# A change to a kernel

A Trainium2 kernel in raw Bass for eight cores. Each change is traced through the code before it is run; then its result is given, and at the end why.

## The inputs

From the reference program:

~~~python
kernel_name = 'mk_seq_preln_d1_jaxref_1024_809a32'
def setup_inputs(seed: int = 0):
    np.random.seed(seed)
    _w = jnp.asarray
    def _L0_attn_setup():
        import jax, jax.numpy as jnp
        import numpy as np
        B, T, D, H = (2, 2048, 1024, 16)
        Dh = D // H
        def _rope(q, k):
            t = q.shape[2]
            dh = q.shape[3]
            inv_freq = 1.0 / 10000.0 ** (jnp.arange(0, dh, 2, dtype=jnp.float32) / dh)
            pos = jnp.arange(t, dtype=jnp.float32)
            freqs = pos[:, None] * inv_freq[None, :]
            sin = jnp.sin(freqs)[None, None]
            cos = jnp.cos(freqs)[None, None]
            def rot(x):
                xe, xo = (x[..., ::2], x[..., 1::2])
                re = xe * cos - xo * sin
                ro = xe * sin + xo * cos
                return jnp.stack([re, ro], axis=-1).reshape(x.shape)
            return (rot(q), rot(k))
        key = jax.random.key(seed)
        k1, k2, k3 = jax.random.split(key, 3)
        s = 1.0 / np.sqrt(D)
        return {'x': jax.random.normal(k1, (B, T, D), dtype=jnp.float32), 'w_qkv': jax.random.normal(k2, (3 * D, D), dtype=jnp.float32) * s, 'b_qkv': jnp.zeros((3 * D,), dtype=jnp.float32), 'w_out': jax.random.normal(k3, (D, D), dtype=jnp.float32) * s, 'b_out': jnp.zeros((D,), dtype=jnp.float32)}
    _L0_attn_in = _L0_attn_setup()
    def _L0_ffn_setup():
        import jax, jax.numpy as jnp
        import numpy as np
        OUT_FEATURES = 512
        IN_FEATURES = 512
        def _unfold_tt(G1, G2):
            W = jnp.einsum('abcd,cefg->abefdg', G1, G2)
            return W.reshape(OUT_FEATURES, IN_FEATURES)
        key = jax.random.key(seed)
        ks = jax.random.split(key, 5)
        std = np.sqrt(2.0 / IN_FEATURES).astype(np.float32)
        x = jax.random.normal(ks[0], (8, 4096, 2 * IN_FEATURES), dtype=jnp.float32)
        G1_R = jax.random.uniform(ks[1], (1, 32, 4, 32), jnp.float32, -std, std)
        G2_R = jax.random.uniform(ks[2], (4, 16, 1, 16), jnp.float32, -std, std)
        G1_I = jax.random.uniform(ks[3], (1, 32, 4, 32), jnp.float32, -std, std)
        G2_I = jax.random.uniform(ks[4], (4, 16, 1, 16), jnp.float32, -std, std)
        bias_real = jnp.zeros((OUT_FEATURES,), jnp.float32)
        bias_imag = jnp.zeros((OUT_FEATURES,), jnp.float32)
        return {'x': x, 'G1_R': G1_R, 'G2_R': G2_R, 'G1_I': G1_I, 'G2_I': G2_I, 'bias_real': bias_real, 'bias_imag': bias_imag}
    _L0_ffn_in = _L0_ffn_setup()
    _d = {
        "L0_attn_x": _L0_attn_in["x"],
        "L0_attn_w_qkv": _L0_attn_in["w_qkv"],
        "L0_attn_b_qkv": _L0_attn_in["b_qkv"],
        "L0_attn_w_out": _L0_attn_in["w_out"],
        "L0_attn_b_out": _L0_attn_in["b_out"],
        "L0_ffn_G1_R": _L0_ffn_in["G1_R"],
        "L0_ffn_G2_R": _L0_ffn_in["G2_R"],
        "L0_ffn_G1_I": _L0_ffn_in["G1_I"],
        "L0_ffn_G2_I": _L0_ffn_in["G2_I"],
        "L0_ffn_bias_real": _L0_ffn_in["bias_real"],
        "L0_ffn_bias_imag": _L0_ffn_in["bias_imag"],
    }
    _x0 = _d["L0_attn_x"]
    _d["L0_attn_x"] = jax.random.normal(jax.random.fold_in(jax.random.key(seed), 1), (16, 2048, 1024), dtype=_x0.dtype)
    del _x0
    return _d
~~~

## The kernel

This version passes the check below. Parts that the changes do not touch are left out, as marked.

~~~python
import numpy as np
import contextlib
import ml_dtypes
import concourse.bass as bass
import concourse.mybir as mybir
from concourse.bass_utils import run_bass_kernel_spmd
F32 = mybir.dt.float32
BF16 = mybir.dt.bfloat16
AF = mybir.ActivationFunctionType
ALU = mybir.AluOpType
AX = mybir.AxisListType
NCORES = 8
D = 1024
DH = 64
NFREQ = 32
SPW = 512
EPS = 1e-5
MASKED = 30000.0
LAG = 4
NP, NPT, NX, NO, NH, NST = 3, 5, 3, 3, 2, 6
KR = 6
def _qk_perm():
    perm = np.zeros(2 * D, dtype=np.int64)
    r = 0
    for base in (0, D):
        for jb in range(4):
            for eo in (0, 1):
                for hm in range(4):
                    for i in range(NFREQ):
                        perm[r] = base + 64 * (4 * jb + hm) + 2 * i + eo
                        r += 1
    return perm
def _theta_tables(T):
    inv_freq = 1.0 / 10000.0 ** (np.arange(0, DH, 2, dtype=np.float64) / DH)
    pos = np.arange(T, dtype=np.float64)
    th = pos[None, :] * inv_freq[:, None]
    out = []
    for shift in (0.0, np.pi / 2):
        red = np.mod(th + shift + np.pi, 2 * np.pi) - np.pi
        hi = np.clip(red.astype(np.float32), -3.1415925, 3.1415925)
        out.append(np.tile(hi, (4, 1)))
    return out
def _host_consts(T):
    c = {}
    c["ident"] = np.eye(128, dtype=np.float32).astype(ml_dtypes.bfloat16)
    c["posmask"] = (np.triu(np.ones((128, 128), np.float32), k=1) * MASKED
                    ).astype(ml_dtypes.bfloat16)
    th = _theta_tables(T)
    c["th"] = np.stack([t.reshape(128, T // SPW, SPW) for t in th], axis=2
                       ).transpose(1, 0, 2, 3).copy()
    return c
def _beats(NB, TT):
    out = []
    for b in range(NB):
        for g in range(4):
            for tt in range(TT):
                nh = 4 if tt < 4 else 2 if tt < 8 else 1
                for h0 in range(0, 4, nh):
                    out.append((b, g, tt, h0, nh))
    return out
def _slot_parts(beat, i):
    b, g, tt, h0, nh = beat
    nk = 128 * (tt + 1)
    if nh == 4:
        return [(2 * i, 0, nk, 0), (2 * i + 1, 0, nk, SPW)]
    if nh == 2:
        return [(h0 + i, 0, nk, 0)]
    return [(h0, 0, 1024, 0)] if i == 0 else [(h0, 1024, nk - 1024, 0)]
NPRE = NX + NPT
NFIRST = 16
def _x_turn(n):
    return n if n < NX else n - NPT if n >= NPRE else None
def _x_before(n):
    r = _x_turn(n)
    if r is None or r < NX:
        return None
    return r - NX if r < 2 * NX else n - NX
class Plan:
    def __init__(self, NB, TT):
        self.NB, self.TT = NB, TT
        self.beats = beats = _beats(NB, TT)
        self.N = N = len(beats)
        self.first, self.last = {}, {}
        for k, (b, g, tt, h0, nh) in enumerate(beats):
            self.first.setdefault((b, g, tt), k)
            self.last[b, g, tt] = k
        self.EXP, self.JM = [], []
        self.SLOT, self.PREV = [], []
        ne = nj = at = 0
        user = [-1] * 6
        for bt in beats:
            nj += bt[4] == 1
            self.JM.append(nj)
            for i in range(2):
                parts = _slot_parts(bt, i)
                ne += len(parts)
                self.EXP.append(ne)
                need = -(-(parts[-1][3] + parts[-1][2]) // SPW)
                at = at if at + need <= 6 else 0
                self.SLOT.append(SPW * at)
                self.PREV.append(max(user[at:at + need]))
                user[at:at + need] = [len(self.SLOT) - 1] * need
                at += need
        self.place()
    def place(self):
        NB, TT, N, beats = self.NB, self.TT, self.N, self.beats
        jobs = []
        where = {}
        def job(key, nominal, deadline, cost, *needs):
            jobs.append((nominal, deadline, cost, key, needs))
        def start(s):
            return self.first[s // 4, s % 4, 0] if s < 4 * NB else N
        def span_jobs(s, sp, nq, nv, dq, dv):
            b, g = s // 4, s % 4
            x = [(("XT", b, t), 1.5) for t in range(4 * sp, 4 * sp + 4)]
            for m in "QK":
                u = 8 * s + 2 * sp + (m == "K")
# ... lines 118 to 128 left out
        for s in range(4 * NB):
            b, g = s // 4, s % 4
            s0, sn = start(s), start(s + 1)
            if s == 0:
                for t in range(4):
                    job(("XT", 0, t), -60, -50, 0.7)
                span_jobs(0, 0, -50, -50, -40, -40)
                for t in range(4, 8):
                    job(("XT", 0, t), -40, -30, 0.7)
                span_jobs(0, 1, -30, -2, -8, 2)
                for t in range(8, 12):
                    job(("XT", 0, t), -6, 2, 0.7)
            span_jobs(s, 2, s0, s0 + LAG + 2, s0 + 7, s0 + 13)
            if s == 0:
                for t in range(12, 16):
                    job(("XT", 0, t), 2, 10, 0.7)
                job(("BO", 0), 24, 40, 1.75)
                job(("BO", 1), 24, 40, 1.75)
# ... lines 147 to 150 left out
            if g == 3 and b + 1 < NB:
                for t in range(TT):
                    last = ("F", 8 * s + 2 * (t // 4) + 1, 1)
                    vlast = ("V", s, t // 4, 1)
                    nom = (s0 - 16, s0 - 10, s0 + 7, s0 + 15)[t // 4] + 1.5 * (t % 4)
                    job(("XT", b + 1, t), nom, nom + 8, 0.7,
                        (last, 0.5), (vlast, 0.5))
            if g == 3:
                for t in range(TT):
                    nom = self.last[b, 3, t] + LAG + 3
                    dl = self.first[b + 1, 0, t] + LAG - 1 if b + 1 < NB else N
                    for h in range(2):
                        job(("OP", b, t, h), nom, dl, 1.95,
                            *([(("OP", b, t, 0), 0)] if h else []))
                    job(("X2", b, t), nom + 2.5, dl + 4, 0.7, (("OP", b, t, 1), 3.0),
                        *([(("FF", b, t - 1, 1), 0.5)] if t else []))
                    for h in range(2):
                        job(("FF", b, t, h), nom + 3.5, dl + 6, 1.95, (("X2", b, t), 1.0),
                            *([(("FF", b, t, 0), 0)] if h else []))
        jobs.sort(key=lambda j: j[0])
# ... lines 171 to 178 left out
        def put(k, half, key):
            at.setdefault((k, half), []).append(len(self.fills))
            pos[key] = k + 0.5 * half
            self.fills.append(key)
        def eligible(key, needs, now):
            if any(n not in pos or pos[n] + lag > now for n, lag in needs):
                return False
            if key[0] in ("XT", "OP") and (key[0] == "XT" or key[3] == 0):
                n = len(self.xorder)
                old = _x_before(n)
                if old is not None and (free[old] is None or free[old] + 2.0 > now):
                    return False
            if key[0] in ("XT", "X2") and len(self.lorder) >= NH:
                return pos[self.lorder[-NH]] + 2.0 <= now and pos[self.lorder[-1]] + 0.5 <= now
            return True
        def placed(k, half, key):
            put(k, half, key)
            now = k + 0.5 * half
            if key[0] == "XT":
                self.xorder.append(key)
                free.append(now - 0.5)
# ... lines 200 to 202 left out
            if key[0] == "FF" and key[3] == 1:
                free[self.xorder.index(("OP",) + key[1:3])] = now + 2.5
            if key[0] in ("XT", "X2"):
                self.lorder.append(key[:3])
        span = []
# ... lines 208 to 212 left out
        for k in range(N + 80):
            tick += [tick[-1] + (span[k] if k < N else 3.0) / 2] * 1
            tick += [tick[-1] + (span[k] if k < N else 3.0) / 2] * 1
        def pace(h):
            todo = {}
            for nominal, deadline, cost, key, needs in left:
                todo[min(deadline, N + 20)] = todo.get(min(deadline, N + 20), 0.0) + cost
            rate = total = 0.0
            for d in sorted(todo):
                total += todo[d]
                d2 = int(2 * d)
                if d2 > h + 120:
                    break
                if d2 > h + 1:
                    rate = max(rate, total / (tick[d2] - tick[h]))
                else:
                    rate = 1.0
            return rate
        k = -64
        while left or k < N + LAG + 1:
            for half in range(2):
                now = k + 0.5 * half
                inside = 0 <= k < N
                if inside:
                    h = 2 * k + half
                    credit += 1.04 * pace(h) * (tick[h + 1] - tick[h])
                else:
                    credit += 1.6 if k < 0 else 2.0
                q = k - LAG
                if half == 0 and 0 <= q < N and (beats[q][4] != 1 or beats[q][3] % 2):
                    put(k, 0, ("PV", q))
                credit = min(credit, 2.0 if inside else 2.5)
                here = len(at.get((k, half), []))
                for turn in range(here, 2 if inside else 99):
                    ready = [j for j in left if j[0] <= now and eligible(j[3], j[4], now)]
                    late = sorted((j for j in ready if j[1] <= now), key=lambda j: j[1])
                    soon = sorted(ready, key=lambda j: (j[1], j[0]))
                    if inside and turn > here and not late:
                        break
                    found = late[0] if late else soon[0] if soon and credit > 0 else None
                    if found is None:
                        break
                    left.remove(found)
                    placed(k, half, found[3])
                    credit -= found[2]
            k += 1
            assert k < N + 200, left[:5]
        self.K0 = min(kk for kk, _ in at) - 6
        self.K1 = k + 8
        for b in range(1, NB):
            for t in range(TT):
                assert pos["OP", b - 1, t, 1] < self.first[b, 0, t] + LAG, (b, t)
        for s in range(4 * NB):
            for sp in range(4):
                k0 = self.first[s // 4, s % 4, 4 * sp]
                assert pos["F", 8 * s + 2 * sp + 1, 1] <= k0 - 4.5 or s + sp == 0, (s, sp)
                assert pos["V", s, sp, 1] < k0 + LAG, (s, sp)
        self.num = {key: j for j, key in enumerate(self.fills)}
        self.nth = {}
        count = {}
        kind = {"F": "qe", "V": "ve", "XT": "xt", "X2": "xt", "OP": "x2", "FF": "y",
                "PV": "n", "BO": "bo"}
        for key in self.fills:
            c = kind[key[0]]
            count[c] = count.get(c, 0) + 1
            self.nth[key] = count[c]
        self.pv_of = {}
        for key in self.fills:
            if key[0] == "PV":
                q = key[1]
                self.pv_of[q] = key
                if beats[q][4] == 1:
                    self.pv_of[q - 1] = key
        self.others()
    def others(self):
        self.dve, self.act, self.pool, self.sp = {}, {}, {}, {}
        pool, sp, st, rs, ln = [], [], [], [], []
        done = {}
        for (k, half), ns in sorted(self.at.items()):
            for j in ns:
                key = self.fills[j]
                p = k + 0.5 * half
                if key[0] in ("F", "V", "XT", "X2"):
                    self.act.setdefault((k, half), []).append(key)
                if key[0] == "PV" and self.beats[key[1]][4] == 1:
                    self.act.setdefault((k, half), []).append(key)
                if key[0] in ("OP", "FF", "PV", "BO"):
                    self.dve.setdefault((k, half), []).append(key)
                if key[0] == "XT":
                    n = self.xorder.index(key)
                    st.append((p - 3.5, ("ST",) + key[1:3]))
                    (pool if n >= NFIRST else sp).append((p - 6.5, ("LD", n)))
                if key[0] == "OP" and key[3] == 0:
                    n = self.xorder.index(key[:3])
                    pool.append((p - 2.5, ("LD", n)))
                if key[0] in ("XT", "X2"):
                    rs.append((p - 2.0, ("RS",) + key))
                    ln.append((p - 1.0, ("LN",) + key))
                    if key[0] == "XT":
                        done[self.xorder.index(key)] = p - 0.5
                if key[0] == "FF" and key[3] == 1:
                    pool.append((p + 1.3, ("OUT",) + key[1:3]))
                if key[0] == "F" and key[2] == 1:
                    pool.append((p + 1.0, ("ROPE", key[1])))
                if key[0] == "V" and key[2] == 3 and key[3] == 1 and key[1] + 1 < 4 * self.NB:
                    pool.append((max(p, self.pos["F", 8 * key[1] + 7, 1]) + 1.5,
                                 ("W", key[1] + 1)))
                if key[0] == "PV" and key[1] == self.last[self.beats[key[1]][:3]]:
                    sp.append((p + 1.4, ("ON", key[1])))
        for got, where in ((st, self.dve), (rs + ln, self.act)):
            for p, key in reversed(sorted(got, key=lambda e: e[0])):
                where.setdefault((int(np.floor(p)), int(2 * p) % 2), []).insert(0, key)
        for k in range(self.N):
            sp.append((k + 1.3, ("PT", k)))
        for c in range(8):
            pool.append((6 + 1.5 * c, ("WO", c)))
        pool.append((3, ("FFLD", 0)))
        for i in range(8):
            pool.append((28 + 6 * i, ("UN", i)))
        load = {}
        for p, key in pool + sp:
            if key[0] == "LD":
                load[key[1]] = p
        for p, key in pool:
            if key[0] == "OUT":
                done[self.xorder.index(("OP",) + key[1:])] = p + 1.2
        for n in range(len(self.xorder)):
            load[n] = max(load[n], done.get(_x_before(n), -999) + 0.01,
                          load.get(n - 1, -999) + 0.001)
        pool, sp = ([(load[key[1]] if key[0] == "LD" else p, key) for p, key in order]
                    for order in (pool, sp))
        pool.sort(key=lambda e: e[0])
        sp.sort(key=lambda e: e[0])
        self.pool_order = [key for _, key in pool]
        self.sp_order = [key for _, key in sp]
        lds = [key[1] for key in self.pool_order if key[0] == "LD"]
        assert lds == sorted(lds) and lds[0] == NFIRST
        assert all(key[0] == "XT" for key in self.xorder[:NFIRST])
        lns = [key[1:] for at in sorted(self.act) for key in self.act[at] if key[0] == "LN"]
        assert lns == self.lorder, [(a, b_) for a, b_ in zip(lns, self.lorder) if a != b_][:4]
        roots = [key[1:] for at in sorted(self.act) for key in self.act[at] if key[0] == "RS"]
        assert roots == self.lorder, [(a, b_) for a, b_ in zip(roots, self.lorder) if a != b_][:4]
def build_nc(NB, T):
    TT = T // 128
    NSP = T // SPW
    P = Plan(NB, TT)
    beats, N, EXP, JM = P.beats, P.N, P.EXP, P.JM
    fills, num, nth = P.fills, P.num, P.nth
    NSTEP = 4 * NB
    nc = bass.Bass("TRN2", target_bir_lowering=False,
                   dynamic_dma_scratch_size=16384)
    d_x = nc.dram_tensor("x", [NB, T, D], F32, kind="ExternalInput").ap()
    d_w = nc.dram_tensor("wg", [4, D, 768], F32, kind="ExternalInput").ap()
    d_bcols = nc.dram_tensor("bcols", [128, 16], F32, kind="ExternalInput").ap()
    d_bv = nc.dram_tensor("bvcol", [128, 8], F32, kind="ExternalInput").ap()
    d_woutT = nc.dram_tensor("woutT", [D, D], F32, kind="ExternalInput").ap()
    d_bout = nc.dram_tensor("bout", [1, D], F32, kind="ExternalInput").ap()
    d_gg = nc.dram_tensor("cores", [2, 128, 576], F32, kind="ExternalInput").ap()
    d_fb = nc.dram_tensor("fb", [1, 1024], F32, kind="ExternalInput").ap()
    d_c = {k: nc.dram_tensor(k, list(v.shape),
                             BF16 if v.dtype == ml_dtypes.bfloat16 else F32,
                             kind="ExternalInput").ap()
           for k, v in _host_consts(T).items()}
    d_y = nc.dram_tensor("y", [NB, T, D], F32, kind="ExternalOutput").ap()
    es = contextlib.ExitStack()
    def sem(name):
        return es.enter_context(nc.semaphore(name))
    def sb(name, shape, dt=F32):
        return es.enter_context(nc.sbuf_tensor(name, shape, dt))
    with es:
        ident = sb("identS", [128, 128], BF16)
        posmask = sb("maskS", [128, 128], BF16)
        sel = [sb(f"selS{i}", [128, 128], BF16) for i in range(2)]
        biasT = sb("biasT", [128, D], BF16)
        bcols = sb("bcolsS", [128, 16])
        bvcol = sb("bvcolS", [128, 8], BF16)
        mn = sb("mnS", [128, 32])
        fac = sb("facS", [128, 16])
        part = [sb(f"partS{i}", [128, 130]) for i in range(2)]
        rcp = sb("rcpS", [128, 16])
        eps = sb("epsS", [128, 1])
        lnst = [sb(f"lnS{i}", [128, 16]) for i in range(NST)]
        c4 = sb("c4", [128, T], BF16)
        s4 = sb("s4", [128, T], BF16)
        wo = sb("woS", [128, 8 * D], BF16)
        wt = [sb(f"wtS{i}", [128, 2048], BF16) for i in range(2)]
        xT = sb("xT", [128, 8 * T], BF16)
        oT = sb("oT", [128, 8 * T], BF16)
        qS = sb("qS", [128, 4 * 2 * SPW], BF16)
        kS = sb("kS", [128, KR * 2 * SPW], BF16)
        vS = sb("vS", [128, KR * 16 * 65], BF16)
        wS = sb("wS", [128, 8 * 768], BF16)
        pS = [sb(f"pS{i}", [128, T], BF16) for i in range(NP)]
        ptS = [sb(f"ptS{i}", [128, T], BF16) for i in range(NPT)]
        onS = [sb(f"onS{i}", [128, 256], BF16) for i in range(NO)]
        xr = [sb(f"xr{i}", [128, D]) for i in range(NX)]
        xh = [sb(f"xh{i}", [128, D], BF16) for i in range(NH)]
        def xbuf(n):
            r = _x_turn(n)
            return ptS[n - NX].ap().bitcast(F32) if r is None else xr[r % NX].ap()
        x2T = sb("x2T", [128, D + 512], BF16)
        eo_f = sb("eoF", [128, 2 * SPW])
        eo_t = sb("eoT", [128, 2 * SPW])
        stg = sb("stg", [128, 2 * SPW], BF16)
        oT32 = oT.ap().bitcast(F32)
        th = [oT32[:, 1024 * s:1024 * s + 1024] for s in range(NSP)]
        un_u = oT32[:, 6144:6656]
        un_v = oT32[:, 6656:6720]
        un_p = oT32[:, 6720:7232]
        un_a = oT32[:, 7232:7744]
        bo_f = oT32[0:1, 5120:6144]
        sc = es.enter_context(nc.psum_tensor("sc", [128, 3 * 1024], F32))
        gb = [es.enter_context(nc.psum_tensor(f"gb{i}", [128, SPW], F32)) for i in range(2)]
        s_c, s_b, s_w, s_wo, s_g, s_fl = map(sem, ("s_c", "s_b", "s_w", "s_wo", "s_g", "s_fl"))
        s_th = [sem(f"s_th{s}") for s in range(NSP)]
        s_xl = [sem(f"s_xl{i}") for i in range(NX)]
        s_xp = [sem(f"s_xp{i}") for i in range(NPT)]
        s_x = [sem(f"s_xf{i}") for i in range(NX)]
        s_set, s_trig, s_un, s_wt, s_bo = map(
            sem, ("s_set", "s_trig", "s_un", "s_wt", "s_bo"))
        s_s, s_fill = sem("s_s"), sem("s_fill")
        s_qe, s_ve, s_xt, s_n, s_x2, s_y = map(
            sem, ("s_qe", "s_ve", "s_xt", "s_n", "s_x2", "s_y"))
        s_min, s_m, s_exp, s_fac, s_part, s_sum, s_rc = map(
            sem, ("s_min", "s_m", "s_exp", "s_fac", "s_part", "s_sum", "s_rc"))
        s_pt = [sem(f"s_pt{i}") for i in range(NPT)]
        s_on = [sem(f"s_on{i}") for i in range(NO)]
        s_rm, s_rp, s_rs = map(sem, ("s_rm", "s_rp", "s_rs"))
        s_bn, s_st, s_ln, s_rstd, s_xh = map(sem, ("s_bn", "s_st", "s_ln", "s_rstd", "s_xh"))
        s_out = [sem(f"s_out{i}") for i in range(NX)]
        kinds = {"F": s_qe, "V": s_ve, "XT": s_xt, "X2": s_xt, "OP": s_x2, "FF": s_y,
                 "PV": s_n, "BO": s_bo}
        def released(j):
            return kinds[fills[j][0]], nth[fills[j]]
        def slot(sl):
            return P.SLOT[sl]
        def x_loaded(n):
            r = _x_turn(n)
            if r is None:
                return s_xp[n - NX], 16
            if n < NFIRST:
                return s_x[r % NX], 16 * (r // NX + 1)
            return s_xl[r % NX], 16 * (r // NX - (NFIRST - NPT - 1 - r % NX) // NX)
        def x_load(e, n):
            kind, b, tt = P.xorder[n]
            old = _x_before(n)
            if old is not None:
                okind, ob, ott = P.xorder[old]
                if okind == "XT":
                    e.wait_ge(s_xh, P.lorder.index((okind, ob, ott)) + 1)
                else:
                    e.wait_ge(s_out[_x_turn(old) % NX], store_of[old])
            e.dma_start(out=xbuf(n), in_=d_x[b, 128 * tt:128 * tt + 128, :]
                        ).then_inc(x_loaded(n)[0], 16)
        out_count = {}
        store_of = {}
        for key in P.pool_order:
            if key[0] == "OUT":
                n = P.xorder.index(("OP",) + key[1:])
                r = _x_turn(n) % NX
                out_count[r] = out_count.get(r, 0) + 1
                store_of[n] = 16 * out_count[r]
        def rows(b, g, tt):
            return TT * (4 * b + g) + tt
        def on_landed(e, q):
            for r in range(NO):
                n = len([i for i in range(q + 1) if i % NO == r])
                if n > 0:
                    e.wait_ge(s_on[r], 16 * n)
# ... lines 482 to 488 left out
        def last_fill(s, sp):
            return max([num["F", 8 * s + 2 * sp + 1, 1], num["V", s, sp, 1]])
        block = es.enter_context(nc.Block())
        @block.sync
        def _(e):
# ... lines 494 to 505 left out
            for key in P.sp_order:
# ... lines 507 to 509 left out
                elif key[0] == "PT":
# ... lines 511 to 515 left out
                    e.wait_ge(s_exp, EXP[2 * k + 1])
                    if k >= NPT:
                        e.wait_ge(s_fill, num[P.pv_of[k - NPT]] + 1)
                    e.dma_start_transpose(
                        out=ptS[k % NPT].ap()[:, 0:w].rearrange("p (c q) -> p c q", q=128),
                        in_=pS[k % NP].ap()[:, 0:w]).then_inc(s_pt[k % NPT], 16)
                else:
                    b, g, tt, h0, nh = beats[key[1]]
# ... lines 524 to 533 left out
                    e.dma_start_transpose(
                        out=oT3[:, 2 * g:2 * g + 2, 128 * tt:128 * tt + 128],
                        in_=onS[q % NO].ap()).then_inc(s_on[q % NO], 16)
        @block.tensor
        def _(e):
# ... lines 539 to 566 left out
            def project(j, bank, u, eo):
                s, sp, m = u // 8, u // 2 % 4, u % 2
                if eo == 0:
                    if m == 0 and sp == 0:
                        e.wait_ge(s_w, 128 * (s + 1))
                    e.wait_ge(s_xt, nth["XT", s // 4, 4 * sp + 3])
                c0 = 256 * m + 128 * eo
                for c in range(8):
                    mm = e.matmul(bank[0:128, 0:SPW], w3[:, c, c0:c0 + 128],
                                  xT3[:, c, SPW * sp:SPW * sp + SPW],
                                  start=(c == 0), stop=(c == 7))
                mm.then_inc(s_fill, 1)
            def project_v(j, bank, s, sp, half):
                e.wait_ge(s_w, 128 * (s + 1))
                e.wait_ge(s_xt, nth["XT", s // 4, 4 * sp + 3])
                for t in range(2):
                    tt = 4 * sp + 2 * half + t
                    for c in range(8):
                        mm = e.matmul(bank[0:128, 256 * t:256 * t + 256],
                                      xT3[:, c, 128 * tt:128 * tt + 128],
                                      w3[:, c, 512:768],
                                      start=(c == 0), stop=(c == 7))
                mm.then_inc(s_fill, 1)
            def turn(j, bank, key):
                n = P.lorder.index(key)
                e.wait_ge(s_xh, n + 1)
                if n == 0:
                    e.wait_ge(s_c, 48)
                for c in range(8):
                    mm = e.transpose(bank.ap().bitcast(BF16)[0:128, 128 * c:128 * c + 128],
                                     xh[n % NH].ap()[:, 128 * c:128 * c + 128],
                                     ident.ap())
                mm.then_inc(s_fill, 1)
            def values(j, bank, q):
# ... lines 601 to 606 left out
                for kq in sorted({kq for kq, _, _ in heads}):
                    e.wait_ge(s_pt[kq % NPT], 16 * (kq // NPT + 1))
                for n, (kq, h, c0) in enumerate(heads):
                    for c in range(tt + 1):
                        two = nh == 1
                        o = 65 * (2 * n + c // 8 if two else n)
                        mm = e.matmul(bank[0:128, o:o + 65],
                                      ptS[kq % NPT].ap()[:, 128 * (c0 + c):128 * (c0 + c) + 128],
                                      v4[:, (4 * s + c // 4) % KR, c % 4, h, :],
                                      start=(c % 8 == 0 if two else c == 0),
                                      stop=(c == tt or two and c == 7))
                mm.then_inc(s_fill, 1)
            def out_proj(j, bank, b, tt, half):
                if half == 0:
                    on_landed(e, rows(b, 3, tt))
                    e.wait_ge(s_bo, 2)
                for c in range(8):
                    e.matmul(bank[0:128, 0:SPW], oT3[:, c, 128 * tt:128 * tt + 128],
                             wo3[:, c, SPW * half:SPW * half + SPW],
                             start=(c == 0), stop=False)
                e.matmul(bank[0:128, 0:SPW], sel[0].ap(),
                         biasT.ap()[:, SPW * half:SPW * half + SPW],
                         start=False, stop=True).then_inc(s_fill, 1)
            def ffn(j, bank, b, tt, half):
                e.wait_ge(s_xt, nth["X2", b, tt])
                e.wait_ge(s_wt, 8)
                ws = (wt[0], wt[1]) if half == 0 else (wt[1], wt[0])
                for c in range(8):
                    x0 = 128 * c + (512 if c >= 4 and half == 0 else 0)
                    e.matmul(bank[0:128, 0:SPW], x2T.ap()[:, x0:x0 + 128],
                             ws[c // 4].ap()[:, SPW * (c % 4):SPW * (c % 4) + SPW],
                             start=(c == 0), stop=False)
                e.matmul(bank[0:128, 0:SPW], sel[1].ap(),
                         biasT.ap()[:, SPW * half:SPW * half + SPW],
                         start=False, stop=True).then_inc(s_fill, 1)
            def out_bias(j, bank, half):
                e.wait_ge(s_wo, 128)
                e.wait_ge(s_b, 32)
                for c in range(8):
                    mm = e.matmul(bank[0:1, 0:SPW], bvcol.ap()[:, c:c + 1],
                                  wo3[:, c, SPW * half:SPW * half + SPW],
                                  start=(c == 0), stop=(c == 7))
                mm.then_inc(s_fill, 1)
            def fill_half(k, half):
                for j in P.at.get((k, half), []):
# ... lines 652 to 657 left out
                    elif key[0] == "V":
                        project_v(j, bank, *key[1:])
                    elif key[0] in ("XT", "X2"):
                        turn(j, bank, key)
                    elif key[0] == "PV":
# ... lines 663 to 675 left out
        def _(e):
# ... lines 677 to 682 left out
                     ).then_inc(s_set, 1)
            e.wait_ge(s_set, 4)
            e.memset(sel[0].ap()[0:1, :], 1.0).then_inc(s_set, 1)
            e.memset(sel[1].ap()[32:33, :], 1.0).then_inc(s_set, 1)
            e.wait_ge(s_c, 48)
            e.tensor_scalar(bcols.ap()[:, 0:8], bcols.ap()[:, 0:8], -0.125, None,
                            ALU.mult).then_inc(s_set, 1)
            def minimum(k, i):
                b, g, tt, h0, nh = beats[k]
                sl = 2 * k + i
                m = mn.ap()[:, 8 * (k % 4):8 * (k % 4) + 8]
                e.wait_ge(s_s, sl + 1)
                parts = _slot_parts(beats[k], i)
                if len(parts) == 2:
                    w = parts[0][2]
                    src = sc[0:128, slot(sl):slot(sl) + 1024].rearrange(
                        "p (h f) -> p h f", h=2)[:, :, 0:w]
                    e.tensor_reduce(m[:, 2 * i:2 * i + 2], src, AX.X, ALU.min
                                    ).then_inc(s_min, 1)
                else:
                    w = parts[0][2]
                    e.tensor_reduce(m[:, i:i + 1], sc[0:128, slot(sl):slot(sl) + w],
                                    AX.X, ALU.min).then_inc(s_min, 1)
                if nh == 1 and i == 1:
                    e.wait_ge(s_min, sl + 1)
                    e.tensor_reduce(m[:, 2:3], m[:, 0:2], AX.X, ALU.min).then_inc(s_m, 1)
            def divide(key):
                nonlocal nrc, nsum
                b, g, tt, h0, nh = beats[key[1]]
                j, q = num[key], nth[key] - 1
                nh = max(nh, 2)
                first = 0 if nh == 4 else h0 // 2 * 2
                blk = rows(b, g, tt)
                two = beats[key[1]][4] == 1
                o = gb[j % 2][0:128, 0:65 * nh].rearrange("p (h w) -> p h w", h=nh)
                r = rcp.ap()[:, 4 * (q % 4):4 * (q % 4) + nh]
                if two:
                    nsum += 1
                    o = gb[j % 2][0:128, 0:260].rearrange("p (h n w) -> p h n w", h=2, n=2)[
                        :, :, 1, :]
                    e.wait_ge(s_part, 2 * nsum)
                    e.tensor_tensor(o, o, part[nsum % 2].ap().rearrange(
                        "p (h w) -> p h w", h=2), ALU.add).then_inc(s_sum, 1)
                    e.wait_ge(s_sum, nsum)
                else:
                    e.wait_ge(s_fill, j + 1)
                e.reciprocal(r.rearrange("p (h w) -> p h w", w=1), o[:, :, 64:65]
                             ).then_inc(s_rc, 1)
                nrc += 1
                if blk >= NO:
                    e.wait_ge(s_on[blk % NO], 16 * (blk // NO))
                e.wait_ge(s_rc, nrc)
                e.tensor_tensor(
                    onS[blk % NO].ap()[:, 64 * first:64 * (first + nh)].rearrange(
                        "p (h w) -> p h w", h=nh),
                    o[:, :, 0:64],
                    r.rearrange("p (h w) -> p h w", w=1).to_broadcast([128, nh, 64]),
                    ALU.mult).then_inc(s_n, 1)
            def statistics(key):
                nonlocal nbn
                n = P.lorder.index(key)
                xn = P.xorder.index(key if key[0] == "XT" else ("OP",) + key[1:])
                a = lnst[n % NST].ap()
                x = xbuf(xn)
                if key[0] == "XT":
                    e.wait_ge(*x_loaded(xn))
                else:
                    e.wait_ge(s_x2, nth["OP", key[1], key[2], 1])
                if n >= NST:
                    e.wait_ge(s_xh, n - NST + 1)
                for h in range(2):
                    e.bn_stats(a[:, 6 * h:6 * h + 6], x[:, 512 * h:512 * h + 512]
                               ).then_inc(s_bn, 1)
                    nbn += 1
                e.wait_ge(s_bn, nbn)
                e.bn_aggr(a[:, 12:14], a[:, 0:12].rearrange("p (c f) -> p c f", f=6)
                          ).then_inc(s_bn, 1)
                nbn += 1
                e.wait_ge(s_bn, nbn)
                e.tensor_scalar(a[:, 12:13], a[:, 12:13], -1.0, None, ALU.mult
                                ).then_inc(s_st, 1)
            def residual(key):
                j = num[key]
                b, tt, half = key[1:]
                xn = P.xorder.index(key[:3])
                x = xbuf(xn)[:, SPW * half:SPW * half + SPW]
                if half == 0:
                    e.wait_ge(*x_loaded(xn))
                e.wait_ge(s_fill, j + 1)
                e.tensor_tensor(x, x, gb[j % 2][0:128, 0:SPW], ALU.add).then_inc(s_x2, 1)
                if half == 1:
                    statistics(("X2", b, tt))
            def result(key):
                j = num[key]
                b, tt, half = key[1:]
                x = xbuf(P.xorder.index(("OP", b, tt)))[:, SPW * half:SPW * half + SPW]
                e.wait_ge(s_fill, j + 1)
                e.tensor_tensor(x, x, gb[j % 2][0:128, 0:SPW], ALU.add).then_inc(s_y, 1)
            def bias_row(key):
                j, half = num[key], key[1]
                e.wait_ge(s_fill, j + 1)
                e.wait_ge(s_g, 16)
                e.wait_ge(s_set, 7)
                e.tensor_tensor(biasT.ap()[0:1, SPW * half:SPW * half + SPW],
                                gb[j % 2][0:1, 0:SPW],
                                bo_f[:, SPW * half:SPW * half + SPW], ALU.add
                                ).then_inc(s_bo, 1)
            def between(k, half):
                for key in P.dve.get((k, half), []):
                    if key[0] == "PV":
                        divide(key)
                    elif key[0] == "ST":
                        statistics(("XT",) + key[1:])
                    elif key[0] == "OP":
                        residual(key)
                    elif key[0] == "FF":
                        result(key)
                    else:
                        bias_row(key)
            for k in range(P.K0, P.K1):
                for half in range(2):
                    if 0 <= k < N:
                        minimum(k, half)
                    between(k, half)
        @block.scalar
        def _(e):
            npart = 0
            def trig(s):
                e.wait_ge(s_th[s], 16)
                e.activation(out=s4.ap()[:, SPW * s:SPW * s + SPW], in_=th[s][:, 0:512],
                             func=AF.Sin).then_inc(s_trig, 1)
                e.activation(out=c4.ap()[:, SPW * s:SPW * s + SPW], in_=th[s][:, 512:1024],
                             func=AF.Sin).then_inc(s_trig, 1)
            def exponentials(k, i):
                b, g, tt, h0, nh = beats[k]
                sl = 2 * k + i
                m = mn.ap()[:, 8 * (k % 4):8 * (k % 4) + 8]
                if i == 0 and k >= NP:
                    e.wait_ge(s_pt[(k - NP) % NPT], 16 * ((k - NP) // NPT + 1))
                if nh == 1 and i == 1:
                    e.wait_ge(s_m, JM[k])
                else:
                    e.wait_ge(s_min, sl + 1)
                for h, k0, w, col in _slot_parts(beats[k], i):
                    at = k0 + (h - h0) * 128 * (tt + 1)
                    mc = 2 * i if nh == 1 else h - h0
                    e.activation(out=pS[k % NP].ap()[:, at:at + w],
                                 in_=sc[0:128, slot(sl) + col:slot(sl) + col + w],
                                 func=AF.Exp, scale=-1.0, bias=m[:, mc:mc + 1]
                                 ).then_inc(s_exp, 1)
                if nh == 1 and i == 1:
                    f = fac.ap()[:, k % 16:k % 16 + 1]
                    e.activation(out=f, in_=m[:, 0:1], func=AF.Exp, scale=-1.0,
                                 bias=m[:, 2:3]).then_inc(s_fac, 1)
            def rescale(key):
                nonlocal npart
                j, q = num[key], key[1]
                e.wait_ge(s_fac, JM[q])
                e.wait_ge(s_fill, j + 1)
                if npart >= 2:
                    e.wait_ge(s_sum, npart - 1)
                for n in range(2):
                    kq = q - 1 + n
                    e.activation(out=part[(npart + 1) % 2].ap()[:, 65 * n:65 * n + 65],
                                 in_=gb[j % 2][0:128, 130 * n:130 * n + 65], func=AF.Copy,
                                 scale=fac.ap()[:, kq % 16:kq % 16 + 1]).then_inc(s_part, 1)
                npart += 1
            def projected(key):
                j = num[key]
                u, eo = key[1:]
                g, m = u // 8 % 4, u % 2
                if (u, eo) == (2, 0):
                    for s in range(1, NSP):
                        trig(s)
                e.wait_ge(s_fill, j + 1)
                if u == 0 and eo == 0:
                    e.wait_ge(s_set, 7)
                if eo == 0 and u > 0:
                    e.wait_ge(s_rp, u)
                bc = 8 * m + 2 * g + eo
                e.activation(out=eo_f.ap()[:, SPW * eo:SPW * eo + SPW],
                             in_=gb[j % 2][0:128, 0:SPW], func=AF.Identity,
                             bias=bcols.ap()[:, bc:bc + 1],
                             scale=-0.125 if m == 0 else 1.0).then_inc(s_qe, 1)
            def valued(key):
                j = num[key]
                s, sp, half = key[1:]
                e.wait_ge(s_fill, j + 1)
                old = s - 1 if sp >= 2 else s - 2
                if old >= 0:
                    e.wait_ge(s_fill, num["PV", P.last[old // 4, old % 4, TT - 1]] + 1)
                e.activation(out=v4[:, (4 * s + sp) % KR, 2 * half:2 * half + 2, :, 0:64],
                             in_=gb[j % 2][0:128, 0:SPW].rearrange(
                                 "p (t h w) -> p t h w", t=2, h=4),
                             func=AF.Copy).then_inc(s_ve, 1)
            def turned(key):
                j = num[key]
                kind, b, tt = key
                src = gb[j % 2].ap().bitcast(BF16)[0:128, 0:1024].rearrange(
                    "p (c t) -> p c t", c=8)
                e.wait_ge(s_fill, j + 1)
                if kind == "XT":
                    e.activation(out=xT3[:, :, 128 * tt:128 * tt + 128], in_=src,
                                 func=AF.Copy).then_inc(s_xt, 1)
                else:
                    prev = P.lorder[:P.lorder.index(key)]
                    x2 = [p for p in prev if p[0] == "X2"]
                    if x2:
                        e.wait_ge(s_fill, num[("FF",) + x2[-1][1:] + (1,)] + 1)
# ... lines 892 to 896 left out
            def deviation(key):
                n = P.lorder.index(key)
                a = lnst[n % NST].ap()
                e.wait_ge(s_st, n + 1)
                e.activation(out=a[:, 14:15], in_=a[:, 13:14], func=AF.Ln, bias=eps.ap()
                             ).then_inc(s_ln, 1)
                e.wait_ge(s_ln, n + 1)
                e.activation(out=a[:, 14:15], in_=a[:, 14:15], func=AF.Exp, scale=-0.5
                             ).then_inc(s_rstd, 1)
                e.wait_ge(s_rstd, 2 * n + 1)
                e.activation(out=a[:, 15:16], in_=a[:, 12:13], func=AF.Copy,
                             scale=a[:, 14:15]).then_inc(s_rstd, 1)
            def normalise(key):
                n = P.lorder.index(key)
                xn = P.xorder.index(key if key[0] == "XT" else ("OP",) + key[1:])
                a = lnst[n % NST].ap()
                e.wait_ge(s_rstd, 2 * n + 2)
                if n >= NH:
                    e.wait_ge(s_fill, num[P.lorder[n - NH]] + 1)
                e.activation(out=xh[n % NH].ap(), in_=xbuf(xn), func=AF.Identity,
                             scale=a[:, 14:15], bias=a[:, 15:16]).then_inc(s_xh, 1)
            def between(k, half, early):
# ... lines 919 to 941 left out
        def _(e):
            nrm = nun = 0
            def load_w(s):
                if s > 0:
                    e.wait_ge(s_fill, last_fill(s - 1, 3) + 1)
                for c in range(8):
                    e.dma_start(out=w3[:, c, :], in_=d_w[s % 4, 128 * c:128 * c + 128, :]
                                ).then_inc(s_w, 16)
# ... lines 950 to 1013 left out
            for key in P.pool_order:
# ... lines 1015 to 1032 left out
                else:
# ... lines 1034 to 1036 left out
                    e.dma_start(out=d_y[b, 128 * tt:128 * tt + 128, :], in_=xbuf(n)
                                ).then_inc(s_out[_x_turn(n) % NX], 16)
            for r in range(NX):
                e.wait_ge(s_out[r], 16 * out_count[r])
    return nc
def kernel(L0_attn_x, L0_attn_w_qkv, L0_attn_b_qkv, L0_attn_w_out, L0_attn_b_out,
# ... lines 1043 to 1045 left out
    B, T, _ = x.shape
    NB = B // NCORES
# ... lines 1048 to 1069 left out
        cores.append(np.concatenate([u.reshape(128, 512), v.reshape(128, 64)], axis=1))
# ... lines 1071 to 1082 left out
~~~

## The check

Each version is built for the chip and then run in the instruction-level simulator with its race detector on. The run must end, and the outputs must be finite and agree with the reference within bounds. A version can fail by a data race, a semaphore race, a deadlock, NaN or inf, wrong values, a read of memory that it has not written, or a refusal by the build. The simulator fills memory that was never written with NaN and refuses most reads of bytes that still belong to an earlier tile.

## Change 1, to the kernel above

~~~diff
--- before.py
+++ after.py
@@ -17,7 +17,7 @@
 EPS = 1e-5
 MASKED = 30000.0
 LAG = 4
-NP, NPT, NX, NO, NH, NST = 3, 5, 3, 3, 2, 6
+NP, NPT, NX, NO, NH, NST = 3, 5, 4, 3, 2, 6
 KR = 6
 def _qk_perm():
     perm = np.zeros(2 * D, dtype=np.int64)
@@ -360,7 +360,7 @@
     fills, num, nth = P.fills, P.num, P.nth
     NSTEP = 4 * NB
     nc = bass.Bass("TRN2", target_bir_lowering=False,
-                   dynamic_dma_scratch_size=16384)
+                   dynamic_dma_scratch_size=8192)
     d_x = nc.dram_tensor("x", [NB, T, D], F32, kind="ExternalInput").ap()
     d_w = nc.dram_tensor("wg", [4, D, 768], F32, kind="ExternalInput").ap()
     d_bcols = nc.dram_tensor("bcols", [128, 16], F32, kind="ExternalInput").ap()
~~~

### Trace

1. The hunks.
- `NX` goes from 3 to 4: one more `xr` buffer, and one more semaphore in each of `s_xl`, `s_x` and `s_out`. `NPRE` becomes 9, `_x_turn`, `_x_before`, `xbuf` and `x_loaded` change, and so does the planned order.
- `dynamic_dma_scratch_size` goes from 16384 to 8192.

2. Does SBUF hold it? Bytes per partition, old list:
- Names from `identS` to `lnst` total 4836; `c4` and `s4` 8192; `wo` 16384; `wt` 8192; `xT` and `oT` 65536.
- `qS` 8192; `kS` 12288; `vS` 12480; `wS` 12288; `pS` 12288; `ptS` 20480; `onS` 1536.
- `xr` 12288; `xh` 4096; `x2T` 3072; `eo_f` and `eo_t` 8192; `stg` 2048.

The sum is 212388, against 229376 - 16384, about 212,800. The new sum is 216484, against 229376 - 8192, about 221,000, if the released carveout becomes allocatable. That leaves about 4,500 bytes, so the two hunks belong together.

3. Do the slot formulas survive four buffers? Loads 0..3 use turns 0..3, loads 4..8 use `ptS[n - NX]`, indices 0..4, and load 9 has turn 4, slot 0. `_x_before(9)` returns 4 - 4 = 0. Load 12 has turn 7 and returns 3. Load 13 has turn 8 and takes `n - NX` = 9, whose turn 4 is slot 0 as well. Load 40 has turn 35 and predecessor 36, turn 31; both are slot 3. Every reuse names the true last user.

4. Do the semaphore targets agree? Loads below 16 have turns 0..10: slots 0, 1 and 2 get three loads and slot 3 gets two. The first pool loads are turns 11, 12, 13 and 14. For turn 11 the formula gives 2 - (10 - 3)//4 = 1, so 16. Turn 12 gives 3 - 10//4 = 1, turn 13 gives 3 - 9//4 = 1, and turn 14 gives 3 - 8//4 = 1. Each `s_xl` starts at 16, and later turns in a slot add 16. The counts close.

5. Can two loads on one semaphore mix their increments? A reload waits `s_xh` or `s_out` for the old user. `normalise` follows `statistics`, which waited on `x_loaded`; for OP, `residual` waited before the store. The earlier 16 has therefore landed before the next load is issued, which answers the Trainium skill's DMA page warning about two flights on one semaphore.

6. Is the fourth buffer read or overwritten early? XT reads come from `bn_stats` and `normalise`; `s_xh` at index + 1 comes after both. An OP buffer is changed by `residual` and `result` and stored, and its reload waits on `s_out[_x_turn(old) % NX]` at `store_of[old]`, grouped by the same modulus. `store_of` is filled from `pool_order` before any block runs.

7. Can `out_count[r]` lack key 3 at the end? The final batch has 16 OP turns after its XTs, consecutive in `xorder`, so all four residues occur.

8. The `ptS` aliases move from loads 3..7 to 4..8. `PT` k overwrites `ptS[k]` once load 4 + k has been read. The wait for that would sit in lines left out before `e.wait_ge(s_exp, EXP[2 * k + 1])`; nothing is concluded from them. The alias index itself follows `NX`.

9. Does the new plan deadlock? `free[old] + 2.0 > now` now looks four uses back. For XT after XT, `self.lorder[-NH]` keeps pairs 2.0 apart, so the fourth previous is at least 4.0 earlier. Its LD bound, p_old - 0.5, is then at most p - 4.5, ahead of ST at p - 3.5. With three buffers the gap could be smaller. Where an XT follows an OP, FF is at least 4.5 earlier, so DVE issues `result` before ST. The lorder assertions hold because positions never fall, and rise by 0.5 after the first two.

10. Does first-16 order still hold? The sixteen batch 0 XTs have nominals up to 2, and OPs start after `last[0, 3, t]`, so `assert all(key[0] == "XT" ...` holds. The F, V and OP placement assertions depend on greedy choices not run here; more buffers only widen eligibility.

11. Is 8192 bytes of scratch enough? The Trainium skill's hang page says that too many descriptors for the Pool carveout can hang. Printed pool DMAs are 128 rows with contiguous runs: `d_w` rows of 768 and x rows of 1024, about 128 descriptors per side, spread over 16 engines. The unfold DMAs are left out, and the skill gives no smaller limit.

12. Forecast: it passes. The riskiest new access is the load into the fourth `xr` buffer, closed by `e.wait_ge(s_out[_x_turn(old) % NX], store_of[old])` and the `s_xh` wait. The remaining doubt is the halved scratch and the replanned order.

Verdict before the run: it passes the check (chance of passing: 73 in 100).

### Result

The version deadlocked.

~~~text
DeadlockException: Deadlock detected!
simulate(): machine quiescent with 5 timeline(s) still parked — deadlock:
  Core 0: DVE waits for PL, PL waits for ACT, ACT waits for DVE.
  Core 0: DVE is stuck at I-15562 (EventSemaphore, just before kernel.py:754): s_xl1 (Sem111) is 64 and must be >= 80. PL I-22645 (DMACopy, kernel.py:465) would add 16, but comes 16 instructions after I-22629, where PL is stuck; 7 more instructions would add to it.
  Core 0: PL is stuck at I-22629 (EventSemaphore, just before kernel.py:960): s_qe (Sem130) is 69 and must be >= 70. ACT I-19743 (Activation, kernel.py:863) would add 1, but comes 4 instructions after I-19739, where ACT is stuck; 58 more instructions would add to it.
  Core 0: ACT is stuck at I-19739 (EventSemaphore, just before kernel.py:829): s_m (Sem137) is 112 and must be >= 113. DVE I-15573 (TensorReduce, kernel.py:708) would add 1, but comes 11 instructions after I-15562, where DVE is stuck; 143 more instructions would add to it.
  Core 0: PE is stuck at I-6708 (EventSemaphore, just before kernel.py:585): s_qe (Sem130) is 69 and must be >= 70. ACT I-19743 (Activation, kernel.py:863) would add 1, but comes 4 instructions after I-19739, where ACT is stuck; 58 more instructions would add to it.
  Core 0: SP is stuck at I-674 (EventSemaphore, just before kernel.py:519): s_exp (Sem138) is 353 and must be >= 354. ACT I-19740 (Activation, kernel.py:829) would add 1, but comes 1 instruction after I-19739, where ACT is stuck; 414 more instructions would add to it.
~~~

## Trying a fix

DVE waits before `bn_stats`, so an XT's `statistics` wants load 34 (turn 29: 7 - 2 = 5, so 80). Pool's load sits behind a `ROPE` wanting `s_qe` 70, F (34, 1). ACT runs that F after beat 160's second exponential, wanting `s_m` 113 from DVE's `minimum` after the `ST`. The trace's step 9 checks `result` against ST, not Pool's queue. After an OP, `eligible` allows XT at FF + 4.5, hence ST at FF + 1.0, but `done` puts LD at FF + 1.3 + 1.2 + 0.01 = FF + 2.51. A likely placement is FF 159, ST 160, F 160.5, ROPE 161.5, LD 161.51. `NX` = 4 replanned into it. LD must follow OUT yet precede such a ROPE; dropping the 1.2 does so without replacing any fill.

~~~diff
--- before.py
+++ after.py
@@ -336,5 +336,5 @@
         for p, key in pool:
             if key[0] == "OUT":
-                done[self.xorder.index(("OP",) + key[1:])] = p + 1.2
+                done[self.xorder.index(("OP",) + key[1:])] = p
         for n in range(len(self.xorder)):
             load[n] = max(load[n], done.get(_x_before(n), -999) + 0.01,
~~~

LD now may stand at FF + 1.31, just behind its OUT; a ROPE ahead of it needs an F no later than FF + 0.3, before the earliest ST at FF + 1.0. The `s_out` wait still guards the reload, and fills and SBUF totals are unchanged. A close XT after XT reuse, a statistics order unlike `lorder`, or the halved scratch could be a second fault hidden so far, which keeps the odds moderate. Chance of passing: 70 in 100.

The patched version passed the check.

The pass confirms that moving the OP-predecessor load 1.2 earlier removes this stop; the supposed placement (FF 159, ST 160) was never printed, and the patched version was not run on a chip. The lines that make the Pool wait at 960 are left out; that it belongs to a `ROPE` is read from its count on `s_qe`. The place FF + 1.31 is a bound only where load n - 1 does not push load n later through `load.get(n - 1, -999) + 0.001`. The patch cures the fault and keeps both hunks of the change. It gives up slack: Pool may stand longer at the `s_out` wait. `done` = p - 0.5 for an XT predecessor, checked against `free[old] + 2.0`, could still trail an ST in another plan.

## Why change 1 failed

The rule comes from the code and the message: every queue here runs in order, so a load has to stand ahead of any entry on its own queue whose wait needs work that comes after the load's first reader. `eligible` limits when an XT may be placed, and the `load` and `pool.sort` lines choose the load's place separately; nothing printed compares the two.

Before the change, the same offsets left the same window. No printed line shut it; the plan for three buffers evidently did not fall into it. A chip would hang too; the Trainium skill's hang page lists unsatisfiable semaphore waits.

The trace in hindsight. Step 9 went wrong. Its sentence "Where an XT follows an OP, FF is at least 4.5 earlier, so DVE issues `result` before ST" is true but checks only DVE. With FF at p - 4.5, the OUT falls at p - 3.2 and the load near p - 1.99, both behind an ST at p - 3.5. Being behind the ST in plan position is harmless by itself; what matters is which entries fit in between.

Its XT case, "at least 4.0 earlier", holds when the entries between are XTs. With OPs between, `free[old] + 2.0 > now` and the `lorder` bound allow a smaller gap.

Comparing `p - 3.5`, `done`, `load.get(n - 1, -999)` and ROPE's `p + 1.0` would have shown the window. Which predecessor set load 34's place is not printed; the pass fits an OP, directly or through the load before it. Step 11's doubt about scratch was not what stopped the run, and the patched version passed with 8192.

To carry over. When a buffer count feeds a planner that orders several in-order queues, compare the latest planned position of each load with the position of its first consumer, and look for a wait on the loading queue that needs work the consumer's queue issues afterwards.
